# A change to a kernel

A Trainium2 kernel in raw Bass. Each change is traced through the code before it is run; then its result is given, and at the end why.

## The inputs

From the reference program:

~~~python
kernel_name = 'mk_xattn_ffn_d1_seqx_r4_89c59a'
~~~

The reference program's inputs, by name, type and shape:

~~~text
x: float32 [8, 256, 512]
ctx_2048: float32 [8, 256, 512]
mask_SxS2_bc0: bool [256, 256]
mask_BxS2_bk0: bool [8, 256]
L0_xattn_Wq: float32 [512, 512]
L0_xattn_bq: float32 [512]
L0_xattn_Wk: float32 [128, 512]
L0_xattn_bk: float32 [128]
L0_xattn_Wv: float32 [128, 512]
L0_xattn_bv: float32 [128]
L0_xattn_Wo: float32 [512, 512]
L0_xattn_bo: float32 [512]
L0_ffn_w1: float32 [2048, 512]
L0_ffn_b1: float32 [2048]
L0_ffn_ln_g: float32 [2048]
L0_ffn_ln_b: float32 [2048]
L0_ffn_w2: float32 [512, 2048]
L0_ffn_b2: float32 [512]
~~~

## The kernel

This version passes the check below. Parts that the changes do not touch are left out, as marked.

~~~python
from contextlib import ExitStack
import concourse.bass as bass
from concourse import mybir
ALU = mybir.AluOpType
ACT = mybir.ActivationFunctionType
AX = mybir.AxisListType
F32 = mybir.dt.float32
BF16 = mybir.dt.bfloat16
U8 = mybir.dt.uint8
I32 = mybir.dt.int32
P = 128
B, T, D = 8, 256, 512
TT = T // P
H, G, HD = 32, 8, 16
R = H // G
KD = D // P
INNER = 2048
KI = INNER // P
NC = INNER // 512
TERMS = [(0, 0), (0, 1), (0, 2), (1, 0), (1, 1), (2, 0)]
ROWS_SPLIT = len(TERMS) * HD
# ... lines 22 to 24 left out
ROWS_2 = ROWS_SPLIT + 4
# ... lines 26 to 33 left out
def wait_for(eng, sem, value):
    if isinstance(value, int) and value <= 0:
        return
    eng.wait_ge(sem, value)
def build(nc, x, ctxT, mask_q, mask_k, mask_row0, pad, wq, wkv, wo, bq, bk, bv, bo,
          w1, b1, ln_g, ln_b, w2, b2, out):
    with ExitStack() as ctx:
# ... lines 41 to 46 left out
        wq_sb = sb("wq_sb", [P, KD, D])
        wkv_sb = sb("wkv_sb", [P, KD, 2 * P])
        wo_sb = sb("wo_sb", [P, R, D])
        w1t = sb("w1t", [P, KD, INNER], BF16)
        w2t = sb("w2t", [P, KI, D], BF16)
# ... lines 52 to 76 left out
        qk = sb("qk", [P, R + 1, T])
        part = sb("part", [P, 3, R + 1, T], BF16)
        Q = sb("Q", [P, G, R, T], BF16)
        K = sb("K", [P, G, T], BF16)
# ... lines 81 to 88 left out
        o_raw = sb("o_raw", [P, 4, T])
# ... lines 90 to 102 left out
        work = sb("work", [P, 8192])
        h = work[:, 0:TT * INNER].rearrange("p (t n) -> p t n", t=TT)
        hqT = work[:, 4096:6144].bitcast(BF16).rearrange("p (k t) -> p k t", k=KI)
        hq = work[:, 6144:8192].bitcast(BF16).rearrange("p (t n) -> p t n", t=TT)
# ... lines 107 to 124 left out
        b1_in = o_raw[:, 0, 0:16]
        b1_rest = o_raw[:, 1, 0:16]
        b1_part = o_raw[:, 2, 0:24].bitcast(BF16).rearrange("p (c n) -> p c n", c=3)
        S0 = ps("S0", [P, R, T])
        S1 = ps("S1", [P, R, T])
        PV = ps("PV", [P, R, T])
        ST = [S0, S1]
        RING_1 = [S0, S1, PV]
        FF = ps("FF", [P, 2, 512])
        PVw = PV[:, :, :].rearrange("p r t -> p (r t)")
        FFw = FF[:, :, :].rearrange("p r t -> p (r t)")
        FFr = FFw.rearrange("p (r t) -> p r t", r=R)
        q_d = nc.dram_tensor("q_d", (3, HD, G, R * T), BF16, kind="Internal").ap()
        k_d = nc.dram_tensor("k_d", (3, HD, G, T), BF16, kind="Internal").ap()
        m_d = nc.dram_tensor("m_d", (3, H * T), BF16, kind="Internal").ap()
        neg_d = nc.dram_tensor("neg_d", (B, G * T), BF16, kind="Internal").ap()
# ... lines 141 to 147 stand in the diff
        kv_ps k_made v_made v_placed q_ps q_made p1_made r1_made p2_made p3_made q0_out q1_out q2_out k0_out k1_out k2_out rows_in0 rows_in1
        s1_ps max_made m_a m_b m_c m_d1 m_e m_f mT_ps mT_made m_out m_in
        s2_ps pt_made pv_made o_made o_out num_in den_in denr rec_out rec_in on_made wo_ps x1_made
        ln2_st ln2_mv x1b_made a_1 a_2 a_3 a_4 a_5 a_6 hn_made amax_made b_1 b_2 b_3 b_4 b_5 b_6 b_7 b_8 b_9
        xq_a xqT_ps inv_ps xqT_made inv_made f1_ps silu_made gelu_made mu_made sqd_made
        e_1 e_2 e_3 g_made y_made sq_made hmax_made
        d_1 d_2 d_3 d_4 d_5 d_6 d_7 d_8 hs_made hq_made hqT_ps hqT_made f2_ps
        out_made out_stored""".split()
        S = {n: sem(n) for n in names}
        block = ctx.enter_context(nc.Block())
        def over_batches(eng, body):
            def valid(b):
                return b if 0 <= b < B else None
            for n in range(-1, 3):
                body(valid(n), valid(n + 1), valid(n - 1), valid(n - 2))
            with eng.Fori(3, B - 1) as n:
                body(n, n + 1, n - 1, n - 2)
            for n in range(B - 1, B + 2):
                body(valid(n), valid(n + 1), valid(n - 1), valid(n - 2))
        def at_start(b):
            return isinstance(b, int) and b == 0
# ... lines 169 to 177 stand in the diff
            sp.dma_start(mq_u8, mask_q).then_inc(S["w_masks"], 16)
            sp.dma_start(mk_u8, mask_k).then_inc(S["w_masks"], 16)
            sp.dma_start(m0_u8, mask_row0.partition_broadcast(P)).then_inc(S["w_masks"], 16)
            sp.dma_start(pad_u8, pad).then_inc(S["w_masks"], 16)
            sp.dma_start(b1_in, b1.rearrange("o (p n) -> (o p) n", p=P)).then_inc(S["w_b1"], 16)
            sp.dma_start(work[:], w1).then_inc(S["w_chunk"], 16)
            def load_attention(a):
                wait_for(sp, S["xnT_ps"], a)
                sp.dma_start(x_sb[:], x[a]).then_inc(S["x_in"], 16)
                wait_for(sp, S["kv_ps"], a)
                sp.dma_start(ctx_sb[:], ctxT[a]).then_inc(S["ctx_in"], 16)
            def load_residual(c):
                wait_for(sp, S["x1_made"], 2 * c)
                sp.dma_start(xb_sb[:], x[c]).then_inc(S["xr_in"], 16)
            def parts_out(a):
                for n, made in enumerate(("p1_made", "p2_made", "p3_made")):
                    sp.wait_ge(S[made], a + 1)
                    sp.dma_start(q_d[n].rearrange("d g n -> g d n"),
                                 part[:, n, 0:R, :].rearrange("p r t -> p (r t)")).then_inc(S[f"q{n}_out"], 16)
                    sp.dma_start(k_d[n].rearrange("d g n -> g d n"), part[:, n, R, :]
                                 ).then_inc(S[f"k{n}_out"], 16)
            def rows_back(a, half):
                if half == 0:
                    for n in range(3):
                        sp.wait_ge(S[f"q{n}_out"], 16 * a + 16)
                        sp.wait_ge(S[f"k{n}_out"], 16 * a + 16)
                else:
                    wait_for(sp, S["s2_ps"], 16 * a)
                gs = slice(4 * half, 4 * half + 4)
                landed = S[f"rows_in{half}"]
                for q_part in range(3):
                    pairs = [n for n, (cq, _) in enumerate(TERMS) if cq == q_part]
                    rows = slice(pairs[0] * HD, (pairs[-1] + 1) * HD)
                    sp.dma_start(Q[rows, gs, :, :].rearrange("d g r t -> d (g r t)"),
                                 q_d[q_part, :, gs, :].rearrange("d g n -> d (g n)").unsqueeze(0)
                                 .broadcast_to([len(pairs), HD, 4 * R * T])).then_inc(landed, 16)
                    sp.dma_start(K[rows, gs, :].rearrange("d g t -> d (g t)"),
                                 k_d[0:len(pairs), :, gs, :].rearrange("c d g n -> c d (g n)")
                                 ).then_inc(landed, 16)
                sp.dma_start(K[ROW_MASK:ROW_MASK + 1, gs, :].rearrange("p g t -> p (g t)"),
                             neg_d[bass.ds(a, 1), 4 * T * half:4 * T * half + 4 * T]).then_inc(landed, 16)
            def maxima(c):
# ... lines 220 to 222 left out
                sp.dma_start(Q[ROW_MAX:ROW_MAX + 3, :, :, :].rearrange("p g r t -> p (g r t)"),
                             m_d).then_inc(S["m_in"], 16)
            def values_to_dram(c, half):
                sp.wait_ge(S["o_made"], 2 * c + half + 1)
                sp.dma_start(o_d[half], o_raw[:].rearrange("p g t -> p (g t)")).then_inc(S["o_out"], 16)
            def values_back(c):
                sp.wait_ge(S["o_out"], 32 * c + 32)
                for half in range(2):
                    rows = o_d[half].rearrange("(r x) n -> r x n", r=R)
                    sp.dma_start(denc[:, half, :], rows[:, HD, :].rearrange("r (c e) -> r c e", e=32)
                                 ).then_inc(S["den_in"], 16)
                    sp.dma_start(num[64 * half:64 * half + 64, :, :].rearrange("p g t -> p (g t)"),
                                 rows[:, 0:HD, :]).then_inc(S["num_in"], 16)
            def reciprocals(c):
# ... lines 237 to 239 left out
                for half in range(2):
                    sp.dma_start(rec[64 * half:64 * half + 64, :, :].rearrange("p g t -> p (g t)"),
                                 rec_d[half].unsqueeze(1).broadcast_to([R, HD, 4 * T])
                                 ).then_inc(S["rec_in"], 16)
            def store(t):
                sp.wait_ge(S["out_made"], 2 * t + 2)
                sp.dma_start(out[t], x1b[:]).then_inc(S["out_stored"], 16)
            def weights_and_biases():
                for to, of in ((bo_bc, bo), (b2_bc, b2), (g_bc, ln_g), (b_bc, ln_b)):
                    sp.dma_start(to[:], of.partition_broadcast(P)).then_inc(S["w_two"], 16)
                sp.dma_start(wo_sb[:], wo).then_inc(S["w_one"], 16)
                sp.wait_ge(S["k_b1"], 3)
                sp.dma_start(b1_d.rearrange("c (p n) -> p c n", p=P), b1_part).then_inc(S["k_b1d"], 16)
                sp.wait_ge(S["k_b1d"], 16)
# ... lines 254 to 261 stand in the diff
                if t is not None and not at_start(t):
# ... lines 263 to 268 stand in the diff
                    sp.wait_ge(S["k_neg"], 1)
                    sp.dma_start(neg_d.rearrange("b (g t) -> b g t", g=G), negk).then_inc(S["k_negd"], 16)
                    sp.wait_ge(S["k_negd"], 16)
                if c is not None:
                    values_to_dram(c, 0)
                if at_start(a):
                    sp.wait_ge(S["c_row"], 2)
                if a is not None:
                    rows_back(a, 0)
                if a is not None:
                    rows_back(a, 1)
                if c is not None:
# ... lines 281 to 287 left out
                if at_start(a):
# ... lines 289 to 293 left out
        def _(pool):
            pool.memset(ident[:], 0.0).then_inc(S["c_ident"], 1)
            pool.wait_ge(S["c_ident"], 1)
            pool.affine_select(out=ident[:], in_=ident[:], compare_op=ALU.not_equal, fill=1.0,
                               base=0, pattern=[[-1, P]], channel_multiplier=1).then_inc(S["c_ident"], 1)
            for n, value in enumerate(CONSTANTS.values()):
                pool.memset(const[:, n:n + 1], value).then_inc(S["c_const"], 1)
# ... lines 301 to 304 left out
            pool.wait_ge(S["c_const"], len(CONSTANTS))
            def tt(out_, in0, in1, op, signal):
                pool.tensor_tensor(out_, in0, in1, op).then_inc(S[signal], 1)
            def norm_1(a):
# ... lines 309 to 311 left out
                tt(rs1[:, :, 1], rs1[:, :, 0], cst("-1/2"), ALU.pow, "ln1_rs")
            def residual(c):
                if at_start(c):
                    pool.wait_ge(S["w_two"], 64)
                pool.wait_ge(S["xr_in"], 16 * c + 16)
                tt(xb_sb[:], xb_sb[:], bo_bc[:].unsqueeze(1).broadcast_to([P, TT, D]), ALU.add, "xb_made")
            def norm_2(f):
# ... lines 319 to 324 left out
                tt(s2[:, 0, :], s2[:, 1, :], s2[:, 1, :], ALU.mult, "a_3")
                pool.wait_ge(S["a_3"], f + 1)
                tt(s2[:, 2, :], s2[:, 0, :], v, ALU.mult, "a_4")
# ... lines 328 to 332 left out
                tt(s2[:, 3, :], s2[:, 2, :], s2[:, 1, :], ALU.mult, "a_6")
            def scale_1(f):
# ... lines 335 to 337 left out
                if at_start(f):
                    pool.wait_ge(S["w_z"], 1)
                tt(s2[:, 7, :], s2[:, 5, :], wz[:, 0:1].broadcast_to([P, TT]), ALU.mult, "b_4")
                pool.wait_ge(S["b_2"], f + 1)
                tt(s2[:, 6, :], s2[:, 6, :], cst("127"), ALU.mult, "b_3")
# ... lines 343 to 346 left out
                if at_start(f):
# ... lines 348 to 350 left out
                tt(inv6[:, :, 0:3], column(8, 3), cst("1", (P, TT, 3)), ALU.mult, "b_6")
# ... lines 352 to 354 left out
                tt(inv6[:, :, 3:5], column(9, 2), cst("1", (P, TT, 2)), ALU.mult, "b_8")
                pool.wait_ge(S["b_8"], f + 1)
                tt(inv6[:, :, 5], s2[:, 9, :], inv6[:, :, 3], ALU.subtract, "b_9")
            def residual_2(t):
                if at_start(t):
                    pool.wait_ge(S["k_neg"], 1)
                wait_for(pool, S["out_stored"], 16 * t)
                pool.wait_ge(S["x1_made"], 2 * t + 2)
                tt(x1b[:], x1[:], b2_bc[:].unsqueeze(1).broadcast_to([P, TT, D]), ALU.add, "x1b_made")
            def maximum_parts(c):
# ... lines 365 to 368 left out
                tt(mpart[:, :, 0, :], probe[:], cst("1", (P, TT, H)), ALU.mult, "m_c")
# ... lines 370 to 372 left out
                tt(mpart[:, :, 1, :], mrest[:], cst("1", (P, TT, H)), ALU.mult, "m_e")
                pool.wait_ge(S["m_e"], c + 1)
                tt(mpart[:, :, 2, :], mrest[:], mpart[:, :, 1, :], ALU.subtract, "m_f")
            def mean_3(f, t):
                pool.wait_ge(S["gelu_made"], 2 * f + t + 1)
                tt(st[:, 1, t:t + 1], st[:, 0, t:t + 1], cst("-1/inner", (P, 1)), ALU.mult, "mu_made")
            def norm_3(f):
                pool.wait_ge(S["sqd_made"], 2 * f + 2)
                tt(st[:, 3, :], st[:, 2, :], cst("1/inner"), ALU.mult, "e_1")
# ... lines 382 to 385 left out
            def scale_2(t):
                pool.wait_ge(S["sq_made"], 2 * t + 2)
                tt(s3[:, 4, :], s3[:, 2, :], cst("1/inner"), ALU.mult, "d_1")
                pool.wait_ge(S["d_1"], 2 * t + 1)
                tt(s3[:, 4, :], s3[:, 4, :], cst("eps"), ALU.add, "d_1")
                pool.wait_ge(S["d_1"], 2 * t + 2)
                tt(s3[:, 5, :], s3[:, 4, :], cst("-1/2"), ALU.pow, "d_2")
                pool.wait_ge(S["d_2"], t + 1)
                pool.wait_ge(S["hmax_made"], 2 * t + 2)
                tt(s3[:, 6, :], s3[:, 5, :], s3[:, 3, :], ALU.mult, "d_3")
                pool.wait_ge(S["d_4"], t + 1)
                tt(s3[:, 7, :], s3[:, 6, :], cst("-1"), ALU.pow, "d_5")
                pool.wait_ge(S["d_5"], t + 1)
                tt(s3[:, 1, :], s3[:, 7, :], s3[:, 5, :], ALU.mult, "d_6")
                pool.wait_ge(S["d_6"], t + 1)
# ... lines 401 to 416 stand in the diff
                    pool.wait_ge(S["c_zero"], 1)
                    pool.memset(b1_rows[:], 0.0).then_inc(S["c_zero"], 1)
                    pool.wait_ge(S["c_zero"], 2)
                if t is not None:
                    residual_2(t)
                    scale_2(t)
                if f is not None:
                    norm_2(f)
                    scale_1(f)
                if c is not None:
                    residual(c)
# ... lines 428 to 430 left out
                    norm_3(f)
            over_batches(pool, body)
        @block.tensor
        def _(pe):
            def mask_flag():
                pe.wait_ge(S["c_ones"], 1)
                pe.wait_ge(S["k_dcol"], 1)
                pe.matmul(PV[:, 0, 0:1], ones[:], dcol[:], start=True, stop=True).then_inc(S["k_flagp"], 1)
            def weight_sum(n):
                pe.wait_ge(S["w_sum"], n + 1)
                pe.matmul(FF[:, 1, n:n + 1], ones[:], wsum[:, n:n + 1], start=True, stop=True
# ... lines 442 to 448 stand in the diff
                if isinstance(a, int) and a in (1, 2):
                    pe.wait_ge(S["w_mean"], 3 * a)
                for k in range(KD):
                    pe.matmul(FFw[:, 0:T], wkv_sb[:, k, 0:P], ctx_sb[:, k, :],
                              start=(k == 0), stop=(k == KD - 1))
                for t in range(TT):
                    for k in range(KD):
                        last = pe.matmul(FFw[:, 512 + t * P:512 + (t + 1) * P],
                                         ctx_sb[:, k, t * P:(t + 1) * P], wkv_sb[:, k, P:2 * P],
                                         start=(k == 0), stop=(k == KD - 1))
                last.then_inc(S["kv_ps"], 1)
            def turn_x(a):
                if at_start(a):
                    pe.wait_ge(S["c_ident"], 2)
                pe.wait_ge(S["xn_made"], 2 * a + 2)
                pe.wait_ge(S["k_made"], a + 1)
                pe.wait_ge(S["v_made"], a + 1)
                for k in range(KD):
                    for t in range(TT):
                        last = pe.transpose(FFr[:, k, t * P:(t + 1) * P],
# ... lines 469 to 474 stand in the diff
                        last = pe.matmul(FFr[:, r, :], wq_sb[:, k, r * P:(r + 1) * P], xnT[:, k, :],
                                         start=(k == 0), stop=(k == KD - 1))
                last.then_inc(S["q_ps"], 1)
            def scores_1(a, n, masked):
                g, t = n // TT, n % TT
                if n == 0:
                    pe.wait_ge(S["rows_in0"], 16 * ROW_LOADS * (a + 1))
                if n == 8:
                    pe.wait_ge(S["rows_in1"], 16 * ROW_LOADS * (a + 1))
                if n < 2:
                    wait_for(pe, S["pt_made"], 16 * (a - 1) + 15 + n)
                elif n == 2:
                    wait_for(pe, S["o_made"], 2 * a)
                else:
                    pe.wait_ge(S["max_made"], 16 * a + n - 2)
                to = RING_1[n % 3]
                for r in range(R):
# ... lines 492 to 495 left out
                    last = pe.matmul(to[:, r, :], Q[0:ROWS_1, g, r, t * P:(t + 1) * P],
                                     K[0:ROWS_1, g, :], start=not masked, stop=True)
# ... lines 498 to 505 left out
            def scores_2(c, n, masked):
# ... lines 507 to 511 left out
                for pair in range(2):
# ... lines 513 to 516 left out
                    last = pe.matmul(where, K[0:ROWS_2, g, kt * P:(kt + 1) * P],
                                     Q[0:ROWS_2, g, 2 * pair:2 * pair + 2, :], start=not masked, stop=True)
                last.then_inc(S["s2_ps"], 1)
            def values(c, g):
# ... lines 521 to 524 left out
                if g == 4:
                    pe.wait_ge(S["o_made"], 2 * c + 1)
                for kt in range(TT):
                    slot = (2 * g + kt) % PT_SLOTS
                    for r in range(R):
                        last = pe.matmul(PV[32 * r:32 * r + 32, g % 4, :], vaug[:, kt, g, :],
                                         PT[:, slot, r, :], start=(kt == 0), stop=(kt == TT - 1),
                                         skip_group_check=True)
                last.then_inc(S["pv_made"], 1)
            def project_out(f, t, c):
                if at_start(f):
                    pe.wait_ge(S["w_one"], 16)
                if t == 0:
# ... lines 538 to 544 stand in the diff
                last.then_inc(S["wo_ps"], 1)
            def turn_xq(f, a):
                if at_start(f):
                    pe.wait_ge(S["c_identb"], 1)
                pe.wait_ge(S["xq_a"], 3 * f + 3)
                if a is not None:
                    pe.wait_ge(S["q_made"], 4 * a + 4)
                else:
                    pe.wait_ge(S["silu_made"], 8 * f)
                    pe.wait_ge(S["out_made"], 2 * (f - 1))
                for k in range(KD):
                    for t in range(TT):
# ... lines 557 to 565 left out
            def layer_1(f, n, t_batch):
                t, c = n // NC, n % NC
                if n < 2:
                    pe.wait_ge(S["xqT_made"], f + 1)
                    pe.wait_ge(S["inv_made"], f + 1)
                    if at_start(f):
                        pe.wait_ge(S["w1_done"], 1)
# ... lines 573 to 578 left out
                for k in range(KD):
                    pe.matmul(FF[:, n % 2, :], xqT[:, k, t * P:(t + 1) * P], w1t[:, k, cols],
# ... lines 581 to 583 left out
            def turn_hq(t, n, f):
                tok, half = n // 2, n % 2
                pe.wait_ge(S["hq_made"], 2 * t + tok + 1)
                if n < 2:
                    if f is not None:
                        pe.wait_ge(S["xqT_made"], f + 1)
                        pe.wait_ge(S["inv_made"], f + 1)
                    else:
                        pe.wait_ge(S["silu_made"], 8 * t + 8)
                        pe.wait_ge(S["out_made"], 2 * t)
                else:
                    pe.wait_ge(S["hqT_made"], 4 * t + n - 1)
                for k in range(8):
                    last = pe.transpose(FF[:, n % 2, :].bitcast(BF16)[:, k * P:(k + 1) * P],
# ... lines 598 to 614 stand in the diff
                    project_out(f, 0, c)
                if c is not None:
                    turn_max(c)
                if a is not None:
                    project_kv(a)
                if f is not None:
                    project_out(f, 1, c)
                if a is not None:
                    turn_x(a)
                    project_q(a)
                for g in range(G):
                    if c is not None:
# ... lines 627 to 629 left out
                            values(c, g - 1)
                    if f is not None and g == 5:
                        turn_xq(f, a)
                    if t is not None and g >= 6:
                        turn_hq(t, 2 * (g - 6), f)
                        turn_hq(t, 2 * (g - 6) + 1, f)
                if c is not None:
                    values(c, G - 1)
                if at_start(c):
                    weight_sum(1)
                for n in range(16):
                    if a is not None:
# ... lines 642 to 648 stand in the diff
                turn_x(0)
                project_q(0)
                mask_flag()
                pe.wait_ge(S["k_flagi"], 1)
                general = pe.value_load(flag_i[0:1, 0:1], min_val=0, max_val=1)
                pe.wait_ge(S["c_identb"], 1)
                pe.wait_ge(S["q_made"], 4)
                weight_sum(0)
                with pe.If(general):
                    for n in range(16):
                        scores_1(0, n, True)
                with pe.Else():
# ... lines 661 to 664 left out
            def body(c, a, f, t):
                if at_start(a):
# ... lines 667 to 673 left out
                        body_of(c, a, f, t, False)
            over_batches(pe, body)
        @block.scalar
        def _(act):
            def turned_x(a):
                act.wait_ge(S["xnT_ps"], a + 1)
                act.copy(xnT[:].rearrange("p k t -> p (k t)"), FFw).then_inc(S["xnT_made"], 1)
            def queries(a):
                act.wait_ge(S["q_ps"], a + 1)
                if at_start(a):
                    act.wait_ge(S["k_bq"], 1)
                wait_for(act, S["p3_made"], a)
# ... lines 686 to 707 stand in the diff
                act.wait_ge(S["f1_ps"], 8 * f + n + 1)
                if n == 0:
                    act.wait_ge(S["b_4"], f + 1)
                    if at_start(f):
                        act.wait_ge(S["w2_done"], 1)
                    else:
                        act.wait_ge(S["hq_made"], 2 * f)
                act.activation(h[:, t, c * 512:(c + 1) * 512], FF[:, n % 2, :], ACT.Silu,
                               scale=s2[:, 7, t:t + 1]).then_inc(S["silu_made"], 1)
            def gelu(f, t):
                act.wait_ge(S["silu_made"], 8 * f + 4 * t + 4)
                if t == 0:
# ... lines 720 to 727 left out
            def squares(t, tok):
                act.wait_ge(S["y_made"], 2 * t + tok + 1)
                if tok == 0:
                    wait_for(act, S["d_1"], 2 * t)
                act.activation(hq[:, tok, :], h[:, tok, :], ACT.Square, accum_out=s3[:, 2, tok:tok + 1]
                               ).then_inc(S["sq_made"], 1)
            def body(c, a, f, t):
                if t is not None:
                    squares(t, 0)
                if a is not None:
                    turned_x(a)
                if t is not None:
                    squares(t, 1)
                for n in range(16):
                    if c is not None:
# ... lines 743 to 754 stand in the diff
                    gelu(f, 0)
                    gelu(f, 1)
                    deviations(f, 0)
                    deviations(f, 1)
            over_batches(act, body)
        @block.vector
        def _(dve):
            dve.memset(ones[:], 1.0).then_inc(S["c_ones"], 1)
            def masks():
                dve.wait_ge(S["w_masks"], 64)
                dve.tensor_tensor(mdiff, mq_u8, m0_u8.unsqueeze(1).broadcast_to([P, TT, T]),
                                  ALU.not_equal).then_inc(S["k_dif"], 1)
                dve.wait_ge(S["k_dif"], 1)
                dve.tensor_reduce(dcol[:], mdiff, AX.XY, ALU.max).then_inc(S["k_dcol"], 1)
                dve.tensor_scalar(mneg_q[:], mq_u8, -BIG, None, ALU.mult).then_inc(S["k_mneg"], 1)
                dve.tensor_scalar(mneg_k[:], mk_u8, -BIG, None, ALU.mult).then_inc(S["k_mneg"], 1)
                dve.wait_ge(S["c_ident"], 2)
                dve.tensor_copy(identb[:], ident[:]).then_inc(S["c_identb"], 1)
                dve.wait_ge(S["w_b1"], 16)
# ... lines 774 to 781 left out
            def key_masks():
# ... lines 783 to 785 left out
                dve.tensor_scalar(flag_f[:, 1:2], flag_f[:, 0:1], -1.0, 1.0, ALU.mult, ALU.add
                                  ).then_inc(S["k_flag"], 1)
                dve.wait_ge(S["k_flag"], 2)
                dve.scalar_tensor_tensor(out=negf, in0=m0_u8[0:B, :], scalar=flag_f[0:B, 1:2], in1=pad_u8,
                                         op0=ALU.mult, op1=ALU.add).then_inc(S["k_flag2"], 1)
                dve.wait_ge(S["k_flag2"], 1)
                dve.tensor_scalar(negk, negf.unsqueeze(1).broadcast_to([B, G, T]), -BIG, None, ALU.mult
                                  ).then_inc(S["k_neg"], 1)
                dve.tensor_copy(flag_i[:], flag_f[:, 0:1]).then_inc(S["k_flagi"], 1)
            def weight_abs_sum(n):
                dve.wait_ge(S["w_chunk"], 16 * n + 16)
                dve.tensor_reduce(wsum_c[:, n, :], work[:].rearrange("p (c n) -> p c n", c=16), AX.X,
# ... lines 798 to 804 stand in the diff
                dve.wait_ge(S["w_mean"], 3 * n + 3)
# ... lines 806 to 811 stand in the diff
                dve.wait_ge(S["w_step"], 2 * n + 1)
                dve.tensor_scalar(work[:], work[:], -1.0, MAGIC, ALU.max, ALU.add).then_inc(S["w_step"], 1)
                dve.wait_ge(S["w_step"], 2 * n + 2)
                dve.tensor_scalar(target, work[:], MAGIC, None, ALU.subtract).then_inc(S[done], 1)
            def carry():
                dve.memset(carrier[:], 0.0).then_inc(S["carried"], 1)
            def norm_1(a):
                dve.wait_ge(S["x_in"], 16 * a + 16)
                for t in range(TT):
                    dve.bn_stats(ln1[:, t, :], x_sb[:, t, :]).then_inc(S["ln1_st"], 1)
                dve.wait_ge(S["ln1_st"], 2 * a + 2)
                carry()
                for t in range(TT):
                    dve.bn_aggr(mv1[:, t, :], ln1[:, t, :]).then_inc(S["ln1_mv"], 1)
            def norm_1_apply(a):
                dve.wait_ge(S["ln1_rs"], a + 1)
                for t in range(TT):
                    dve.tensor_scalar(x_sb[:, t, :], x_sb[:, t, :], mv1[:, t, 0:1], rs1[:, t, 1:2],
                                      ALU.subtract, ALU.mult).then_inc(S["xn_made"], 1)
            def keys_and_values(a):
                dve.wait_ge(S["kv_ps"], a + 1)
                if at_start(a):
                    dve.wait_ge(S["w_bias"], 48)
                dve.tensor_scalar(qk[:, R, :], FFw[:, 0:T], bk_sb[:, 0:1], None, ALU.add
                                  ).then_inc(S["k_made"], 1)
            def values_in(a):
                wait_for(dve, S["v_placed"], a)
                dve.tensor_tensor(v_sb[:], FFw[:, 512:512 + TT * P].rearrange("p (t n) -> p t n", t=TT),
                                  bv_bc[:].unsqueeze(1).broadcast_to([P, TT, P]), ALU.add
                                  ).then_inc(S["v_made"], 1)
            def values_placed(a):
                dve.wait_ge(S["v_made"], a + 1)
                if at_start(a):
                    dve.wait_ge(S["c_vones"], 1)
# ... lines 846 to 858 stand in the diff
                if n == 0:
                    wait_for(dve, S["m_b"], a)
                dve.tensor_reduce(negm[:, t, R * g:R * g + R], RING_1[n % 3][:], AX.X, ALU.max, negate=True
                                  ).then_inc(S["max_made"], 1)
            def no_key(c):
                dve.wait_ge(S["max_made"], 16 * c + 16)
                wait_for(dve, S["m_d1"], c)
                dve.tensor_scalar(probe[:], negm[:], 1e9, 0.0, ALU.mult, ALU.mult).then_inc(S["m_a"], 1)
            def max_rows(c):
                dve.wait_ge(S["mT_ps"], c + 1)
                wait_for(dve, S["m_out"], 16 * c)
                dve.tensor_copy(mT[:], S0[:, 0, 0:T // 2].bitcast(BF16)[0:3 * H, :]).then_inc(S["mT_made"], 1)
# ... lines 871 to 873 left out
            def divide(c):
                dve.wait_ge(S["rec_in"], 32 * c + 32)
                dve.wait_ge(S["num_in"], 32 * c + 32)
                dve.tensor_tensor(num[:], num[:], rec[:], ALU.mult).then_inc(S["on_made"], 1)
            def residual_1(f, t):
# ... lines 879 to 881 left out
                dve.tensor_tensor(x1[:, t, :], PVw[:, 512 * t:512 * (t + 1)], xb_sb[:, t, :],
# ... lines 883 to 891 left out
            def norm_2_apply(f):
                dve.wait_ge(S["a_6"], 2 * f + 2)
                for t in range(TT):
                    dve.tensor_scalar(hn[:, t, :], x1[:, t, :], mv2[:, t, 0:1], s2[:, 3, t:t + 1],
                                      ALU.subtract, ALU.mult).then_inc(S["hn_made"], 1)
# ... lines 897 to 902 left out
            def quantise_1(f):
                dve.wait_ge(S["b_3"], f + 1)
                for t in range(TT):
                    dve.tensor_scalar(hn[:, t, :], hn[:, t, :], s2[:, 6, t:t + 1], MAGIC,
                                      ALU.mult, ALU.add).then_inc(S["xq_a"], 1)
# ... lines 908 to 917 left out
            def gain(t, tok):
                dve.wait_ge(S["sqd_made"], 2 * t + tok + 1)
                dve.scalar_tensor_tensor(out=h[:, tok, :], in0=h[:, tok, :], scalar=st[:, 1, tok:tok + 1],
                                         in1=g_bc[:], op0=ALU.add, op1=ALU.mult).then_inc(S["g_made"], 1)
            def shift(t, tok):
                dve.wait_ge(S["e_3"], t + 1)
                dve.wait_ge(S["g_made"], 2 * t + tok + 1)
                dve.scalar_tensor_tensor(out=h[:, tok, :], in0=h[:, tok, :], scalar=st[:, 4, tok:tok + 1],
                                         in1=b_bc[:], op0=ALU.mult, op1=ALU.add).then_inc(S["y_made"], 1)
            def maximum_2(t, tok):
                dve.wait_ge(S["y_made"], 2 * t + tok + 1)
                if tok == 0:
                    wait_for(dve, S["d_3"], t)
                dve.tensor_reduce(s3[:, 3, tok:tok + 1], h[:, tok, :], AX.X, ALU.max,
# ... lines 932 to 935 left out
            def quantise_2(t):
                dve.wait_ge(S["d_7"], t + 1)
                for tok in range(TT):
                    dve.tensor_scalar(h[:, tok, :], h[:, tok, :], s3[:, 1, tok:tok + 1], MAGIC,
                                      ALU.mult, ALU.add).then_inc(S["hs_made"], 1)
                for tok in range(TT):
                    dve.wait_ge(S["hs_made"], 2 * t + tok + 1)
                    dve.tensor_scalar(hq[:, tok, :], h[:, tok, :], MAGIC, None, ALU.subtract
                                      ).then_inc(S["hq_made"], 1)
            def turn_2(t, n):
                tok, half = n // 2, n % 2
                dve.wait_ge(S["hqT_ps"], 4 * t + n + 1)
                wait_for(dve, S["f2_ps"], 2 * t)
                dve.tensor_scalar(hqT[:, 8 * half:8 * half + 8, tok * P:(tok + 1) * P],
                                  FF[:, n % 2, :].bitcast(BF16).rearrange("p (k t) -> p k t", k=8),
                                  127.0, -128.0, ALU.min, ALU.max).then_inc(S["hqT_made"], 1)
            def residual_2(t, tok):
                if tok == 0:
                    dve.wait_ge(S["d_8"], t + 1)
                    dve.wait_ge(S["x1b_made"], t + 1)
                dve.wait_ge(S["f2_ps"], 2 * t + tok + 1)
                dve.scalar_tensor_tensor(out=x1b[:, tok, :], in0=FF[:, tok, :], scalar=z2[:, tok:tok + 1],
                                         in1=x1b[:, tok, :], op0=ALU.mult, op1=ALU.add
                                         ).then_inc(S["out_made"], 1)
            def body(c, a, f, t):
# ... lines 961 to 966 left out
                if c is not None:
                    max_rows(c)
                if a is not None:
                    norm_1_apply(a)
                if at_start(a):
                    dve.wait_ge(S["w_bias"], 48)
                    dve.tensor_scalar(bq_scaled[:], bq_sb[:], 0.25, None, ALU.mult).then_inc(S["k_bq"], 1)
                if t is not None:
                    shift(t, 0)
                if a is not None:
                    keys_and_values(a)
# ... lines 978 to 983 stand in the diff
                    gain(t, 1)
                if f is not None:
                    residual_1(f, 1)
                if t is not None:
                    shift(t, 1)
                    maximum_2(t, 0)
# ... lines 990 to 1007 stand in the diff
                        turn_2(t, n)
# ... lines 1009 to 1028 stand in the diff
           "w1", "b1", "ln_g", "ln_b", "w2", "b2"]
def _layouts(x, ctx_2048, mask_SxS2_bc0, mask_BxS2_bk0, L0_xattn_Wq, L0_xattn_bq, L0_xattn_Wk,
             L0_xattn_bk, L0_xattn_Wv, L0_xattn_bv, L0_xattn_Wo, L0_xattn_bo, L0_ffn_w1, L0_ffn_b1,
             L0_ffn_ln_g, L0_ffn_ln_b, L0_ffn_w2, L0_ffn_b2):
    import numpy as np
    mask = np.asarray(mask_SxS2_bc0)
    wk, wv = np.asarray(L0_xattn_Wk), np.asarray(L0_xattn_Wv)
    return {
        "x": np.asarray(x).reshape(B, TT, P, D).transpose(0, 2, 1, 3),
        "ctxT": np.asarray(ctx_2048).transpose(0, 2, 1).reshape(B, KD, P, T).transpose(0, 2, 1, 3),
        "mask_q": mask.reshape(TT, P, T).transpose(1, 0, 2),
        "mask_k": mask.T.reshape(TT, P, T).transpose(1, 0, 2),
        "mask_row0": mask[0:1, :],
        "pad": np.asarray(mask_BxS2_bk0),
        "wq": np.asarray(L0_xattn_Wq).reshape(G, R, HD, KD, P).transpose(4, 3, 1, 0, 2).reshape(P, KD, D),
        "wkv": np.concatenate([wk, wv]).reshape(2 * P, KD, P).transpose(2, 1, 0),
# ... lines 1045 to 1053 left out
        "w2": np.asarray(L0_ffn_w2).reshape(D, KI, P).transpose(2, 1, 0).reshape(P, KI * D),
# ... lines 1055 to 1072 left out
~~~

## The check

Each version is built for the chip and then run in the instruction-level simulator with its race detector on. The run must end, and the outputs must be finite and agree with the reference within bounds. A version can fail by a data race, a semaphore race, a deadlock, NaN or inf, wrong values, a read of memory that it has not written, or a refusal by the build. The simulator fills memory that was never written with NaN and refuses most reads of bytes that still belong to an earlier tile. The race detector takes semaphore waits and drains, with what follows from them, as order. Queue order serves between TensorE's matmuls and transposes, except in the row-tile case below; on another engine it does not order a compute instruction's write after an earlier compute instruction's read, whatever the distance. It also counts as data races, when nothing orders them, two engines on one PSUM bank and 32-partition quadrant, reads included; two matmuls from different row tiles of one tiling mode into one bank and quadrant; and two Pool instructions in which different Q7 cores both read or both write the same 16 partitions, the cores being counted from each operand's start partition. A wait on an engine's compute instruction covers its earlier compute instructions. Most reads of SBUF or PSUM bytes last written under another tensor's name are refused, padding included.

## Change 1, to the kernel above

~~~diff
--- before.py
+++ after.py
@@ -141,7 +141,7 @@
         b1_d = nc.dram_tensor("b1_d", (3, INNER), BF16, kind="Internal").ap()
         o_d = nc.dram_tensor("o_d", (2, P, 4 * T), F32, kind="Internal").ap()
         rec_d = nc.dram_tensor("rec_d", (2, R, 4 * T), F32, kind="Internal").ap()
-        names = """w_attn w_bias w_masks w_one w_two w_b1 c_ident c_ones c_identb c_row c_vones c_const
+        names = """w_kv w_q w_bias w_masks w_one w_two w_b1 c_ident c_ones c_identb c_row c_vones c_const
         c_zero k_dif k_dcol k_flagp k_flag k_flag2 k_neg k_negd k_mneg k_flagi k_bq k_b1 k_b1d k_b1r
         w_chunk w_z carried w_sum w_tot w_mean w_inv w_step w1_done w2_done
         x_in ctx_in xr_in xb_made ln1_st ln1_mv ln1_ve ln1_rs xn_made xnT_ps xnT_made
@@ -169,9 +169,9 @@
         @block.sync
         def _(sp):
             sp.dma_start(x_sb[:], x[0]).then_inc(S["x_in"], 16)
-            sp.dma_start(wkv_sb[:], wkv).then_inc(S["w_attn"], 16)
+            sp.dma_start(wkv_sb[:], wkv).then_inc(S["w_kv"], 16)
             sp.dma_start(ctx_sb[:], ctxT[0]).then_inc(S["ctx_in"], 16)
-            sp.dma_start(wq_sb[:], wq).then_inc(S["w_attn"], 16)
+            sp.dma_start(wq_sb[:], wq).then_inc(S["w_q"], 16)
             sp.dma_start(bq_sb[:], bq).then_inc(S["w_bias"], 16)
             sp.dma_start(bk_sb[:], bk).then_inc(S["w_bias"], 16)
             sp.dma_start(bv_bc[:], bv.partition_broadcast(P)).then_inc(S["w_bias"], 16)
@@ -254,8 +254,6 @@
                 sp.wait_ge(S["c_zero"], 2)
                 for n, (_, cb) in enumerate(TERMS):
                     sp.dma_start(b1_rows[n:n + 1, :], b1_d[cb:cb + 1, :]).then_inc(S["k_b1r"], 16)
-                sp.wait_ge(S["w1_done"], 1)
-                sp.dma_start(work[:], w2).then_inc(S["w_chunk"], 16)
             def body(c, a, f, t):
                 if a is not None and not at_start(a):
                     load_attention(a)
@@ -263,6 +261,9 @@
                     store(t - 1)
                 if c is not None:
                     maxima(c)
+                if at_start(c):
+                    sp.wait_ge(S["w1_done"], 1)
+                    sp.dma_start(work[:], w2).then_inc(S["w_chunk"], 16)
                 if a is not None:
                     parts_out(a)
                 if at_start(a):
@@ -401,16 +402,17 @@
                 tt(s3[:, 1, :], s3[:, 1, :], cst("127"), ALU.mult, "d_7")
                 wait_for(pool, S["out_made"], 2 * t)
                 tt(z2[:], s3[:, 6, :], wz[:, 1:2].broadcast_to([P, TT]), ALU.mult, "d_8")
-            pool.memset(Q[96:ROWS_2, :, :, :], 1.0).then_inc(S["c_row"], 1)
-            pool.wait_ge(S["c_row"], 1)
-            pool.memset(K[96:ROWS_2, :, :], 1.0).then_inc(S["c_row"], 1)
-            pool.wait_ge(S["c_row"], 2)
             def body(c, a, f, t):
                 if c is not None:
                     maximum_parts(c)
                 if a is not None:
                     norm_1(a)
                 if at_start(a):
+                    pool.wait_ge(S["ln1_rs"], 1)
+                    pool.memset(Q[96:ROWS_2, :, :, :], 1.0).then_inc(S["c_row"], 1)
+                    pool.wait_ge(S["c_row"], 1)
+                    pool.memset(K[96:ROWS_2, :, :], 1.0).then_inc(S["c_row"], 1)
+                    pool.wait_ge(S["c_row"], 2)
                     pool.memset(vaug[:], 1.0).then_inc(S["c_vones"], 1)
                     pool.wait_ge(S["c_vones"], 1)
                     pool.memset(inv6[:], 0.0).then_inc(S["c_zero"], 1)
@@ -442,7 +444,7 @@
                           ).then_inc(S["w_tot"], 1)
             def project_kv(a):
                 if at_start(a):
-                    pe.wait_ge(S["w_attn"], 32)
+                    pe.wait_ge(S["w_kv"], 16)
                 pe.wait_ge(S["ctx_in"], 16 * a + 16)
                 wait_for(pe, S["silu_made"], 8 * (a - 2))
                 wait_for(pe, S["out_made"], 2 * (a - 3))
@@ -469,6 +471,8 @@
                                             x_sb[:, t, k * P:(k + 1) * P], ident[:])
                 last.then_inc(S["xnT_ps"], 1)
             def project_q(a):
+                if at_start(a):
+                    pe.wait_ge(S["w_q"], 16)
                 pe.wait_ge(S["xnT_made"], a + 1)
                 for r in range(R):
                     for k in range(KD):
@@ -538,7 +542,7 @@
                     pe.wait_ge(S["on_made"], f + 1)
                     pe.wait_ge(S["o_made"], 2 * f + 2)
                     if c is not None:
-                        pe.wait_ge(S["max_made"], 16 * c + 16)
+                        pe.wait_ge(S["max_made"], 16 * c + 15)
                 for g in range(R):
                     last = pe.matmul(PVw[:, 512 * t:512 * (t + 1)], num[:, g, t * P:(t + 1) * P],
                                      wo_sb[:, g, :], start=(g == 0), stop=(g == R - 1))
@@ -598,17 +602,17 @@
                                         hq[:, tok, (8 * half + k) * P:(8 * half + k + 1) * P], identb[:])
                 last.then_inc(S["hqT_ps"], 1)
             def layer_2(t, n, f):
-                tok, half = n // 2, n % 2
+                tok, quarter = n // 4, n % 4
                 if at_start(t) and n == 0:
                     pe.wait_ge(S["w2_done"], 1)
-                if half == 0:
+                if quarter == 0:
                     pe.wait_ge(S["hqT_made"], 4 * t + 4)
                     if f is not None:
                         pe.wait_ge(S["silu_made"], 8 * f + 7 + tok)
-                for k in range(half * KI // 2, (half + 1) * KI // 2):
+                for k in range(quarter * KI // 4, (quarter + 1) * KI // 4):
                     last = pe.matmul(FF[:, tok, :], hqT[:, k, tok * P:(tok + 1) * P], w2t[:, k, :],
                                      start=(k == 0), stop=(k == KI - 1))
-                if half == 1:
+                if quarter == 3:
                     last.then_inc(S["f2_ps"], 1)
             def body_of(c, a, f, t, masked):
                 if f is not None:
@@ -642,7 +646,7 @@
                         scores_1(a, n, masked)
                     if f is not None and n < 8:
                         layer_1(f, n, t)
-                    if t is not None and 8 <= n < 12:
+                    if t is not None and n >= 8:
                         layer_2(t, n - 8, f)
             def first_body():
                 project_kv(0)
@@ -686,22 +690,13 @@
                 for r in range(R):
                     act.activation(qk[:, r, :], FFr[:, r, :], ACT.Identity, bias=bq_scaled[:, r:r + 1],
                                    scale=0.25).then_inc(S["q_made"], 1)
-                act.wait_ge(S["q_made"], 4 * a + 4)
-                act.wait_ge(S["k_made"], a + 1)
-                for n in range(3):
-                    wait_for(act, S[f"q{n}_out"], 16 * a)
-                    wait_for(act, S[f"k{n}_out"], 16 * a)
-                act.copy(part[:, 0, :, :], qk[:]).then_inc(S["p1_made"], 1)
-            def second_part(a):
-                act.wait_ge(S["r1_made"], a + 1)
-                act.copy(part[:, 1, :, :], qk[:]).then_inc(S["p2_made"], 1)
             def exps(c, n):
                 act.wait_ge(S["s2_ps"], 16 * c + n + 1)
                 wait_for(act, S["pv_made"], 8 * c + (n - PT_SLOTS) // TT + 1)
                 act.activation(PT[:, n % PT_SLOTS, :, :], ST[n % 2][:], ACT.Exp).then_inc(S["pt_made"], 1)
-            def values_out(c, half):
-                act.wait_ge(S["pv_made"], 8 * c + 4 * half + 4)
-                wait_for(act, S["o_out"], 16 * (2 * c + half))
+            def values_out(c):
+                act.wait_ge(S["pv_made"], 8 * c + 8)
+                act.wait_ge(S["o_out"], 16 * (2 * c + 1))
                 act.copy(o_raw[:].rearrange("p g t -> p (g t)"), PVw).then_inc(S["o_made"], 1)
             def silu(f, n):
                 t, c = n // NC, n % NC
@@ -743,12 +738,8 @@
                         exps(c, n)
                     if a is not None and n == 0:
                         queries(a)
-                    if a is not None and n == 2:
-                        second_part(a)
-                    if c is not None and n == 10:
-                        values_out(c, 0)
-                if c is not None:
-                    values_out(c, 1)
+                if c is not None:
+                    values_out(c)
                 if f is not None:
                     for n in range(8):
                         silu(f, n)
@@ -798,7 +789,7 @@
                                   ALU.add, apply_absolute_value=True).then_inc(S["w_mean"], 1)
                 dve.wait_ge(S["w_mean"], 3 * n + 1)
                 dve.tensor_reduce(wsum[:, n:n + 1], wsum_c[:, n, :], AX.X, ALU.add).then_inc(S["w_sum"], 1)
-            def quantise_weight(n, target, done):
+            def weight_scale(n):
                 dve.wait_ge(S["w_tot"], n + 1)
                 dve.tensor_scalar(wscale[:, n:n + 1], FF[:, 1, n:n + 1], 1.0 / (D * INNER), QMIN,
                                   ALU.mult, ALU.max).then_inc(S["w_mean"], 2)
@@ -806,6 +797,7 @@
                 dve.tensor_scalar(wz[:, n:n + 1], wscale[:, n:n + 1], 1.0 / 127.0, None, ALU.mult
                                   ).then_inc(S["w_z"], 1)
                 dve.reciprocal(winv[:, n:n + 1], wscale[:, n:n + 1]).then_inc(S["w_inv"], 1)
+            def quantise_weight(n, target, done):
                 dve.wait_ge(S["w_inv"], n + 1)
                 dve.tensor_scalar(work[:], work[:], winv[:, n:n + 1], 1.0, ALU.mult, ALU.min
                                   ).then_inc(S["w_step"], 1)
@@ -846,13 +838,26 @@
                 wait_for(dve, S["pv_made"], 8 * a)
                 dve.tensor_scalar(vaug[:, :, :, 0:HD], v_sb[:].rearrange("p t (g d) -> p t g d", g=G),
                                   1.0, None, ALU.mult).then_inc(S["v_placed"], 1)
-            def rest_1(a):
+            def split(a):
+                dve.wait_ge(S["q_made"], 4 * a + 4)
+                for n in range(3):
+                    wait_for(dve, S[f"q{n}_out"], 16 * a)
+                    wait_for(dve, S[f"k{n}_out"], 16 * a)
+                if at_start(a):
+                    dve.wait_ge(S["k_made"], 1)
+                dve.tensor_scalar(part[:, 0, :, :], qk[:], 1.0, None, ALU.mult).then_inc(S["p1_made"], 1)
                 dve.wait_ge(S["p1_made"], a + 1)
                 dve.tensor_tensor(qk[:], qk[:], part[:, 0, :, :], ALU.subtract).then_inc(S["r1_made"], 1)
-            def rest_2(a):
+                dve.wait_ge(S["r1_made"], a + 1)
+                dve.tensor_scalar(part[:, 1, :, :], qk[:], 1.0, None, ALU.mult).then_inc(S["p2_made"], 1)
                 dve.wait_ge(S["p2_made"], a + 1)
                 dve.tensor_tensor(part[:, 2, :, :], qk[:], part[:, 1, :, :], ALU.subtract
                                   ).then_inc(S["p3_made"], 1)
+            def first_values_out(c):
+                dve.wait_ge(S["pv_made"], 8 * c + 4)
+                wait_for(dve, S["o_out"], 32 * c)
+                dve.tensor_scalar(o_raw[:].rearrange("p g t -> p (g t)"), PVw, 1.0, None, ALU.mult
+                                  ).then_inc(S["o_made"], 1)
             def maximum(a, n):
                 g, t = n // TT, n % TT
                 dve.wait_ge(S["s1_ps"], 16 * a + n + 1)
@@ -978,6 +983,8 @@
                     values_in(a)
                 if at_start(a):
                     masks()
+                if at_start(c):
+                    quantise_weight(0, w1t[:].rearrange("p k n -> p (k n)"), "w1_done")
                 if f is not None:
                     residual_1(f, 0)
                 if t is not None:
@@ -990,18 +997,23 @@
                     maximum_2(t, 1)
                 if f is not None:
                     norm_2(f)
-                if a is not None:
-                    rest_1(a)
+                if at_start(f):
+                    quantise_weight(1, w2t[:].rearrange("p k n -> p (k n)"), "w2_done")
+                if a is not None:
+                    split(a)
                 if t is not None:
                     clip_2(t)
-                if a is not None:
-                    rest_2(a)
                 if f is not None:
                     norm_2_apply(f)
                 if t is not None:
                     quantise_2(t)
                 if f is not None:
                     quantise_1(f)
+                if at_start(c):
+                    weight_abs_sum(1)
+                if c is not None:
+                    first_values_out(c)
+                if f is not None:
                     turn_1(f)
                 if t is not None:
                     for n in range(4):
@@ -1009,20 +1021,19 @@
                 if at_start(a):
                     key_masks()
                     weight_abs_sum(0)
-                    quantise_weight(0, w1t[:].rearrange("p k n -> p (k n)"), "w1_done")
+                    weight_scale(0)
                 if at_start(c):
-                    weight_abs_sum(1)
-                    quantise_weight(1, w2t[:].rearrange("p k n -> p (k n)"), "w2_done")
+                    weight_scale(1)
                 for n in range(16):
                     if a is not None:
                         maximum(a, n)
                     if a is not None and n == 1:
                         values_placed(a)
-                    if t is not None and n in (10, 12):
-                        residual_2(t, (n - 10) // 2)
+                    if t is not None and n in (11, 15):
+                        residual_2(t, (n - 11) // 4)
                     if c is not None and n == 6:
                         reciprocal(c)
-                    if c is not None and n == 14:
+                    if c is not None and n == 12:
                         divide(c)
             over_batches(dve, body)
 _INPUTS = ["x", "ctxT", "mask_q", "mask_k", "mask_row0", "pad", "wq", "wkv", "wo", "bq", "bk", "bv", "bo",
~~~

### Trace

1. The hunks, in order.
- Names: `w_attn` becomes `w_kv` and `w_q`. The two sync loads of `wkv_sb` and `wq_sb` each get one.
- Sync: the `w1_done` wait and the DMA of `w2` into `work` move from the first body to body c=0, after `maxima`.
- Pool: the `Q`/`K` memsets (`c_row`) move behind `norm_1(0)` with a wait on `ln1_rs`.
- PE: `project_kv` waits `w_kv`, `project_q` waits `w_q`, and `project_out` waits `max_made` 16c+15, not 16c+16. `layer_2` goes in quarters over n=8..15.
- ACT: the splits p1 and p2 and the first `o_raw` copy are removed.
- DVE: `quantise_weight` is divided into `weight_scale` and the rest. `split` and `first_values_out` are new. The order changes, `residual_2` goes to n=11 and 15, and `divide` to n=12.

2. Weight semaphores. `first_body` runs `project_kv(0)` (`w_kv`≥16, one DMA) and `project_q(0)` (`w_q`≥16, one DMA). Each semaphore has a single 16-step increment, so a full count means landed data. `at_start(0)` is true for both, and later uses follow on the same PE. Closed.

3. Can the Pool memsets at partition 96 collide with their neighbours? `rs1` covers all partitions, so its core 6 serves 96-111, while a memset starting at 96 counts core 0 there. The Trainium skill (GPSIMD engine) says consecutive Pool instructions are no barrier between cores. `pool.wait_ge(S["ln1_rs"], 1)` stands before the first memset. `c_row`≥1 stands between the two and `c_row`≥2 before `vaug`. Sync waits `c_row`≥2 before `rows_back(0, 0)`, so the mask row is written after the memset, and PE reads after `rows_in0`. `ln1_rs` needs only x[0] and DVE statistics, so no cycle forms.

4. `work` and the weight steps. In body a=0, `weight_abs_sum(0)` takes `w_mean` to 1 and `weight_scale(0)` to 3; PE `project_kv(1)` waits 3. In body c=0, DVE runs `max_rows(0)`, `norm_1_apply(1)`, `keys_and_values(1)`, `values_in(1)`, then `quantise_weight(0)` and `w1_done`. Does sync block something these need? Before its `w1_done` wait, sync has already issued `load_attention(1)` and `maxima(0)`, so x, ctx and the maximum rows come first. Then `w2` overwrites `work` after the last DVE read of `w1`. `weight_abs_sum(1)` waits `w_chunk`≥32 and raises `w_mean` to 4, and `weight_scale(1)` to 6, which PE `project_kv(2)` waits for.

5. `quantise_weight(1)` sits in body f=0. Does anything use `work` between? `h` is first written by `silu(0, 0)`, which at f=0 waits `w2_done`. `hqT` belongs to t=0, one body later. `layer_1(0)` waits `w1_done` and `layer_2(0)` waits `w2_done`. Inside the function, `w_step` runs 1,2 then 3,4 and the waits 2n+1 and 2n+2 match. `work` is overwritten after its reduction, since `w_mean` 3n+1 was waited for.

6. FF bank 1 and `weight_sum(1)`. It must not overlap ACT reading FF in `queries(1)`. PE waits `w_sum`≥2, raised by `weight_abs_sum(1)`, which DVE runs after `split(1)` has waited `q_made`≥8. DVE's read of the sum is finished before `project_kv(2)` by `w_mean`≥6. Closed.

7. `split(a)`. Is `qk[:, R, :]` ready when a>0, with `k_made` awaited only at a=0? `q_made` 4a+4 comes from ACT after `q_ps` a+1; PE issued `project_q(a)` after `turn_x(a)` had waited `k_made` a+1. That gives the order. `part` is rewritten after all six out semaphores reach 16a, so the DMAs of a-1 have read it. The DVE reads of a-1 are covered too: `r1_made` was waited for, and `q2_out` follows `p3_made`. Inside, p1, r1, p2 and p3 each have a wait before the next. ACT rewrites `qk` after `p3_made`≥a. The write `qk[:, R, :]` for a+1 follows `kv_ps` a+2; PE had then waited for the rows of a, which follow `p3_made`.

8. Does the longer `split` make a cycle? It needs `queries(a)`, behind `exps(c, 0)`, which needs `scores_2(c, 0)`. Sync's maxima precede `parts_out(a)`, and `project_q(a)` precedes the g loop on PE. `residual_1` and `shift`, which PE and ACT need earlier, precede `split` on DVE. `clip_2` now follows the split, and Pool's `scale_2(t)` wait on `d_4` is met after that. Lines 507 to 511 are left out; the printed order shows no return edge.

9. `first_values_out(c)`. DVE waits `pv_made` 8c+4, given by `values(c, 3)` at g=4. `values(c, 4)` waits `o_made` 2c+1 before rewriting `PV`, so no bank collision follows. Before it on DVE, `norm_2_apply`, `quantise_2` and `quantise_1` feed PE steps at g≥5, and `turn_1` comes after it while `turn_xq` is at g=5. For c=3 the values are: pv 28, `o_out` 96, `o_made` 7. ACT then waits pv 32 and `o_out` 112 and gives `o_made` 8. `o_out` 112 comes only from the DMA that waited `o_made` 7, so the two incrementing engines are ordered. DVE at c=4 waits `o_out` 128, following ACT's copy, so no different increment can meet a wait.

10. Two dependants of that copy. Sync overwrites `Q`/`K` groups 0-3 in `rows_back(a, 0)`, after `values_to_dram(c, 0)` waited `o_made` 2c+1. This follows `values(c, 3)` and, on PE, the scores of those groups. At c=0, `o_raw` also holds the `b1_part` bytes; sync waited `k_b1d`≥16 before the maxima that lead to the values. Both are ordered.

11. `project_out` at 16c+15: `RING_1[14 % 3]` is `PV`, and n=15 uses `S0`. The count 16c+15 covers maximum 14, the last `PV` reader. Could `turn_max`, which follows into `S0`, lean on the old 16? Its waits are left out, but in body c=0 there is no `project_out`, and `no_key` waits 16c+16 ahead of the parts that `turn_max` transposes.

12. `layer_2`: n-8 runs 0..7, tok 0 takes 0-3 and tok 1 takes 4-7. The k ranges are 0-3, 4-7, 8-11 and 12-15, with start at k=0 and stop at k=15. Bank 0 waits `silu_made` 8f+7 (silu 6) and bank 1 waits 8f+8 (silu 7). Interleaved scores use other banks. `f2_ps` comes at n=11 and n=15. DVE waits for it there, after `maximum` 11 or 15, while PE's `scores_1` 15 needs only `max_made` 16a+13. `project_kv` later waits `out_made` 2(a-3), the previous t complete.

13. `divide` at n=12 follows `reciprocal` at 6. Sync's `values_back` needs `o_made` 2c+2 from ACT after all values, none of which waits on maxima 12 to 15. Its wait for `rows_back(a, 1)` is `s2_ps` 16c+16, already past. No cycle appears.

14. Operands: DVE multiplies by 1.0 from fp32 into bf16 `part` and from PSUM into fp32 SBUF. Both are legal for this engine and equal the former ACT copies. There is no growth of memory.

15. Nothing traced ends in a fault. The riskiest new access is the DVE copy of `PV` into `o_raw` sharing `o_made` with ACT. It is closed by `act.wait_ge(S["o_out"], 16 * (2 * c + 1))`, PE's `o_made` wait at g=4, and DVE's wait on `o_out` 32c. The forecast is a pass, with residual doubt in the omitted lines.

Verdict before the run: it passes the check (chance of passing: 86 in 100).

### Result

The version passed the check.

## Why change 1 passed

A near version failed with a data race:

~~~text
RaceCondition: Serialization hazard (Pool instruction with Q7 core 6 writing SBUF partitions 96-111 then Pool instruction with Q7 core 0 writing SBUF partitions 96-111): the earlier instruction is Pool instruction #16 and engine Pool is only synchronized with Pool instructions through #15 when the current instruction issues; two Q7 cores both reading, or both writing, the same 16 SBUF partitions at the same time can corrupt data and hang the Pool engine (seen on trn2 hardware). Make the Pool engine wait for the earlier instruction's completion before it issues the current one.
Earlier instruction:
[cut]
~~~

From that version to this one:

~~~diff
--- before.py
+++ after.py
@@ -409,4 +409,5 @@
                     norm_1(a)
                 if at_start(a):
+                    pool.wait_ge(S["ln1_rs"], 1)
                     pool.memset(Q[96:ROWS_2, :, :, :], 1.0).then_inc(S["c_row"], 1)
                     pool.wait_ge(S["c_row"], 1)
~~~

The place most easily broken is on the Pool queue, where `norm_1(0)` is now followed directly by `pool.memset(Q[96:ROWS_2, :, :, :], 1.0)`. The last instruction of `norm_1` is `tt(rs1[:, :, 1], rs1[:, :, 0], cst("-1/2"), ALU.pow, "ln1_rs")`. Its output starts at partition 0, so core 6 writes partitions 96-111. The memset starts at 96, so core 0 writes those same partitions, though in another tensor.

The rule comes from the check and the message: two Q7 cores must not both write the same 16 partitions unless Pool waits for the earlier instruction. The Trainium skill (GPSIMD engine) adds that consecutive Pool instructions are no barrier between cores.

`pool.wait_ge(S["ln1_rs"], 1)` keeps it right, because the increment rides on that `pow`. Without the line the near version failed with core 6, then core 0, writing 96-111. The message's listing is cut, so that instruction #16 is this `pow` and the later one the `Q` memset is likely, but the single differing line supports it. The `c_row` waits order the `Q` memset before the `K` memset, and that one before `vaug`. Before the change the memsets stood ahead of the first body, and `pool.wait_ge(S["c_row"], 2)` separated them from the `norm_1(0)` that followed.

On a chip. No chip run of this version is shown, and a pass in the simulator leaves that open.

The trace in hindsight. The forecast was right. Step 3 decided it: it named core 6 against core 0 on partitions 96-111 and the `ln1_rs` wait, which is the near version's fault. Step 15 nevertheless ranked the shared `o_made` copy as riskiest; the run shows the sharper edge was the Pool wait.

No step is contradicted by the printed code. Step 11 holds in "14, the last `PV` reader": the `first_values_out` and `values_out` reads of the previous body come before `scores_1` at n=2, which waits `o_made`, so maximum 14 is the last read of `PV` before `project_out`.

Steps 8 and 11 rested partly on left-out lines (`scores_2`, `turn_max`). The pass settles in the simulator their doubts about a cycle and about `S0`.

To carry over. When a Pool memset with a nonzero start partition is moved behind another Pool instruction, map both operands' cores from their own start partitions, and look for a wait on the earlier instruction's increment even when the tensors differ.
